# A change to a kernel

A Trainium2 kernel in raw Bass. Each change is traced through the code before it is run; then its result is given, and at the end why.

## The inputs

From the reference program:

~~~python
kernel_name = 'mk_prb_d4_jaxref_r8_e15e8f'
~~~

The reference program's inputs, by name, type and shape:

~~~text
L0_attn_x: float32 [4, 1024, 128]
L0_attn_ln_w: float32 [128]
L0_attn_ln_b: float32 [128]
L0_attn_f_inW: float32 [512, 128]
L0_attn_f_convW: float32 [256, 1, 4]
L0_attn_f_convb: float32 [256]
L0_attn_f_xprojW: float32 [40, 256]
L0_attn_f_dtW: float32 [256, 8]
L0_attn_f_dtb: float32 [256]
L0_attn_f_A_log: float32 [256, 16]
L0_attn_f_Dskip: float32 [256]
L0_attn_f_outW: float32 [128, 256]
L0_attn_b_inW: float32 [512, 128]
L0_attn_b_convW: float32 [256, 1, 4]
L0_attn_b_convb: float32 [256]
L0_attn_b_xprojW: float32 [40, 256]
L0_attn_b_dtW: float32 [256, 8]
L0_attn_b_dtb: float32 [256]
L0_attn_b_A_log: float32 [256, 16]
L0_attn_b_Dskip: float32 [256]
L0_attn_b_outW: float32 [128, 256]
L0_attn_proj_W: float32 [128, 256]
L0_attn_proj_b: float32 [128]
L0_ffn_gate_w: float32 [8, 128]
L0_ffn_gate_b: float32 [8]
L0_ffn_expert_w: float32 [8, 128, 128]
L0_ffn_expert_b: float32 [8, 128]
L1_attn_w_q: float32 [128]
L1_attn_w_k: float32 [128]
L1_attn_w_v: float32 [128]
L1_attn_w_o: float32 [128]
L1_ffn_w1: float32 [8, 512, 128]
L1_ffn_b1: float32 [8, 512]
L1_ffn_w2: float32 [8, 128, 512]
L1_ffn_b2: float32 [8, 128]
L2_attn_W_in: float32 [812, 128]
L2_attn_W_out: float32 [128, 256]
L2_attn_dt_bias: float32 [4]
L2_attn_B_bias: float32 [4, 128]
L2_attn_C_bias: float32 [4, 128]
L2_attn_B_norm_w: float32 [128]
L2_attn_C_norm_w: float32 [128]
L2_attn_D_param: float32 [4]
L2_ffn_weight: float32 [128, 128]
L2_ffn_alpha: float32 [1]
L2_ffn_bias: float32 [128]
L3_attn_W_qkv: float32 [128, 384]
L3_attn_b_qkv: float32 [384]
L3_attn_W_out: float32 [128, 128]
L3_attn_b_out: float32 [128]
L3_ffn_router_w: float32 [8, 128]
L3_ffn_w1: float32 [8, 512, 128]
L3_ffn_b1: float32 [8, 512]
L3_ffn_w2: float32 [8, 128, 512]
L3_ffn_b2: float32 [8, 128]
~~~

## The kernel

This version passes the check below. Parts that the changes do not touch are left out, as marked.

~~~python
import itertools
from contextlib import ExitStack
import numpy as np
import concourse.bass as bass
from concourse import mybir
from concourse.alu_op_type import AluOpType as ALU
ACT = mybir.ActivationFunctionType
F32 = mybir.dt.float32
BF16 = mybir.dt.bfloat16
AX_X = mybir.AxisListType.X
ds = bass.ds
P = 128
B, S, D = 4, 1024, 128
TOK = B * S
NT = TOK // P
CH = 512
# ... lines 17 to 21 left out
        self.sem = k.sem(name)
# ... lines 23 to 32 left out
        self.sem, self.base = k.step_sems[engine], k.step_base[engine]
        self.pos, self.order, self.emitted = {}, [], []
# ... lines 35 to 64 left out
class Kit:
# ... lines 66 to 68 left out
        self.nc, self.ctx, self.ins, self.out = nc, ctx, ins, out
# ... lines 70 to 72 left out
    def sem(self, name):
        return self.ctx.enter_context(self.nc.semaphore(name))
    def sb(self, name, shape, dt=F32, ctx=None):
        return (ctx or self.ctx).enter_context(self.nc.sbuf_tensor(name, shape, dt))
# ... lines 77 to 83 left out
        self.sem, self.next = k.sem(name), 0
# ... lines 85 to 93 left out
def load_stage(k):
    nc, ins = k.nc, k.ins
    k.x_tm = k.sb("x_tm", [P, NT, D])
    k.xnT = k.sb("xnT", [P, TOK])
    k.ident = k.sb("ident", [P, P])
# ... lines 99 to 101 left out
    k.ps = k.ctx.enter_context(nc.psum_tensor("ps", [P, 8, CH], F32))
    k.s_load, k.s_x = k.sem("s_load"), [k.sem(f"s_x{g}") for g in range(NT // 4)]
    steps = Steps(k, "pool", ["ones", "one", "eps", "halfpi", "zero"])
    with nc.Block() as block:
        @block.sync
        def _(sp):
            x = ins["x"].rearrange("b (j p) d -> p (b j) d", p=P)
            for g, loaded in enumerate(k.s_x):
                sp.dma_start(k.x_tm[:, g * 4:g * 4 + 4, :], x[:, g * 4:g * 4 + 4, :]).then_inc(loaded, 16)
                if g == 0:
                    sp.dma_start(k.ident[:], ins["ident"]).then_inc(k.s_load, 16)
# ... lines 113 to 131 left out
def norm_stage(k, tag, src, keep=None, loads=None):
    nc = k.nc
    with ExitStack() as ctx:
        stats = k.sb(f"{tag}_stats", [P, NT, 6], ctx=ctx)
        tmp = k.sb(f"{tag}_tmp", [P, 6, NT], ctx=ctx)
        xn = k.sb(f"{tag}_xn", [P, 2, 4, D], ctx=ctx)
# ... lines 138 to 212 left out
ITEMS = [(d, b) for d in range(2) for b in range(B)]
# ... lines 214 to 216 left out
class Marks:
    def __init__(self, k, name, names):
        self.sem, self.names, self.count = k.sem(name), names, 0
# ... lines 220 to 225 left out
def mamba_weights(k, ctx, E):
    ins = k.ins
    sb = lambda x, shape, dt=F32: k.sb("m_" + x, shape, dt, ctx=ctx)
    W = {"inz": sb("inw_z", [P, 2, DI]), "wk": E["wk"],
# ... lines 230 to 243 left out
    loads = []
# ... lines 245 to 263 left out
def front_stage(k, pad, W, loads, E, gating, rest):
    nc, ins = k.nc, k.ins
    with ExitStack() as ctx:
        sb = lambda x, shape, dt=F32: k.sb("f0_" + x, shape, dt, ctx=ctx)
# ... lines 268 to 271 left out
        rows = sb("rows", [P, 4, 4, D])
        parts, first = NT // 4, 2
        half = NT // 2
        order = [(g, kind) for g in range(parts) for kind in "ab"]
        chain = lambda h: [f"{x}{h}" for x in ("msum", "diff", "m2", "diff2", "var", "mean", "rstd", "part", "var2", "again",
                                               "both")]
        early, late = [f"w{g}{x}" for g, x in order[:2 * first]], [f"w{g}{x}" for g, x in order[2 * first:]]
# ... lines 279 to 286 left out
        with nc.Block() as block:
            @block.sync
            def _(sp):
# ... lines 290 to 301 left out
                sp.wait_ge(W["loaded"], 16 * len(loads))
            @block.vector
            def _(dve):
# ... lines 305 to 332 left out
                def normalize(n):
                    g, kind = order[n]
# ... lines 335 to 375 left out
            def _(act):
# ... lines 377 to 382 left out
                def evacuate(n):
                    g, kind = order[n]
# ... lines 385 to 422 left out
def mamba_stage(k, pad, W, E):
    nc, ins = k.nc, k.ins
    with ExitStack() as ctx:
        sb = lambda x, shape, dt=F32: k.sb("m_" + x, shape, dt, ctx=ctx)
# ... lines 427 to 438 left out
        ps = k.ps
# ... lines 440 to 476 left out
        with nc.Block() as block:
            @block.sync
            def _(sp):
# ... lines 480 to 483 left out
                for n in range(NST):
# ... lines 485 to 489 left out
                    sp.dma_start(rowB[:, n % 4, :], bc[i, s, chunk(i, x)].partition_broadcast(P)).then_inc(s_B[n % 4], 16)
# ... lines 491 to 495 left out
                    sp.dma_start(rowC[:, n % 4, :], bc[i, NS + s, chunk(i, x)].partition_broadcast(P)).then_inc(s_C[n % 4], 16)
# ... lines 497 to 506 left out
            def _(pe):
# ... lines 508 to 515 left out
                def take(bank, sem, count):
                    if reader[bank]:
                        pe.wait_ge(*reader[bank])
                    reader[bank] = (sem, count)
# ... lines 520 to 563 left out
                def project(i, x):
# ... lines 565 to 567 left out
                    first = chunk(i, x).start
# ... lines 569 to 610 left out
            def _(act):
# ... lines 612 to 623 left out
                def rows(i):
# ... lines 625 to 667 left out
                def weights(n):
# ... lines 669 to 674 left out
                def keep(n):
# ... lines 676 to 755 left out
            def _(dve):
# ... lines 757 to 778 left out
                def residual(i, x):
# ... lines 780 to 782 left out
                    first = (ITEMS[i][1] * S + chunk(i, x).start) // P
                    r = k.x_tm[:, first:first + 4, :].rearrange("p t d -> p (t d)")
                    V_LATE.done(dve.tensor_tensor(r, r, ps[:, bankP + 1 - x, :], ALU.add), f"x{x}", i)
                def scan(n):
# ... lines 787 to 796 left out
                    for c in range(HALF):
                        m = n * HALF + c
                        dve.wait_ge(decayed, m + 1)
                        first = carry[:, s, c:c + 1] if x else 0.0
                        dve.tensor_tensor_scan(time(h[:, n % NBUF, c, :]), time(ps[:, bankA + m % 3, :]),
                                               time(dBx[:, n % NBUF, c, :]), first, ALU.mult, ALU.add).then_inc(scanned, 1)
# ... lines 803 to 849 left out
def moe0_weights(k, ctx):
    ins = k.ins
    sb = lambda x, shape, dt=F32: k.sb("e0_" + x, shape, dt, ctx=ctx)
    E = {"wk": sb("conv_w", [P, 2, CONV, DI]), "eb": sb("expert_b", [P, NE]), "projb": sb("proj_b", [P, 1]),
# ... lines 854 to 859 left out
def moe0_stage(k, E, loads):
    nc = k.nc
    with ExitStack() as ctx:
        sb = lambda x, shape, dt=F32: k.sb("e0_" + x, shape, dt, ctx=ctx)
# ... lines 864 to 867 left out
        rows = sb("rows", [P, 4, 4, D])
# ... lines 869 to 871 left out
        back = lambda i: [f"x{i}", f"bn{i}"]
# ... lines 873 to 885 left out
        with nc.Block() as block:
# ... lines 887 to 890 left out
            def _(pe):
                def expert(i, e):
# ... lines 893 to 897 left out
                def back(i):
# ... lines 899 to 1016 left out
HEADS, HD = 16, D // 16
DFF = 4 * D
FT = DFF // P
HALVES = S // CH
PAIRS = [(n, m) for n in range(B) for m in range(n, B)]
NPAIR = HALVES * len(PAIRS)
PER_HALF = NE // HALVES
def expert_pieces():
    first, last = [], []
# ... lines 1026 to 1035 left out
    count = len(PAIRS)
# ... lines 1037 to 1043 left out
def layer1_weights(k, ctx):
    ins = k.ins
    sb = lambda x, shape, dt=F32: k.sb("l1_" + x, shape, dt, ctx=ctx)
    W = {"w": sb("w", [P, 4]), "head": sb("head", [P, P]), "w1": sb("w1", [P, NE, DFF]),
         "w2": sb("w2", [P, NE, FT, D]), "b1": sb("b1", [P, NE, FT]), "b2": sb("b2", [P, NE, D])}
    W["small"], W["expert"] = k.sem("l1_small"), [k.sem(f"l1_expert{e}") for e in range(NE)]
    def loads(sp):
# ... lines 1051 to 1054 left out
        for e, loaded in enumerate(W["expert"]):
            sp.dma_start(W["w1"][:, e, :], ins["L1f_w1T"][:, e, :]).then_inc(loaded, 16)
            sp.dma_start(W["w2"][:, e], ins["L1f_w2T"][:, e]).then_inc(loaded, 16)
            if e == 1:
                sp.dma_start(W["b2"][:], ins["L1f_b2"].partition_broadcast(P)).then_inc(W["small"], 16)
        sp.wait_ge(W["small"], 64)
    return W, loads
def layer1_stage(k, W, loads):
    nc = k.nc
    with ExitStack() as ctx:
        sb = lambda x, shape, dt=F32: k.sb("l1_" + x, shape, dt, ctx=ctx)
        sg, qk, head = sb("signs", [P, 4]), sb("qk", [P, 1]), W["head"]
        NPROD, NATT, NHID, NY = 6, 4, 4, 4
# ... lines 1068 to 1073 left out
        rows = sb("rows", [P, 4, B, D])
        early, late = range(PER_HALF), range(PER_HALF, NE)
# ... lines 1076 to 1078 left out
        order = [(q // len(PAIRS), *PAIRS[q % len(PAIRS)]) for q in range(NPAIR)]
# ... lines 1080 to 1103 left out
        with nc.Block() as block:
# ... lines 1105 to 1204 left out
            def _(pe):
# ... lines 1206 to 1213 left out
                def hidden(e, f):
                    if f == 0:
                        pe.wait_ge(W["expert"][e], 32)
# ... lines 1217 to 1316 left out
def mamba3_gates_stage(k, L):
    nc = k.nc
    with ExitStack() as ctx:
        sb = lambda x, shape, dt=F32: k.sb("g2_" + x, shape, dt, ctx=ctx)
# ... lines 1321 to 1327 left out
        wt, nw, keep = L["ternary"], L["norm_w"], L["keep"]
# ... lines 1329 to 1331 left out
        of = lambda *xs: [f"{x}{u}" for u in range(groups) for x in xs]
# ... lines 1333 to 1351 left out
        eight = lambda x: x.rearrange("p (g n) -> p g n", n=P)
        th_bank = lambda c: (4, 5, 0, 1, 2, 3, 4, 5)[c]
        with nc.Block() as block:
            @block.sync
            def _(sp):
                for kt in range(NTILE):
                    sp.dma_start(k.rows[kt * NSLOT:(kt + 1) * NSLOT, :], k.ins["zero_rows"]).then_inc(k.rows_zero, 16)
            @block.tensor
            def _(pe):
                def x(u):
                    if u >= 3:
                        when(pe, V, f"bcn{u - 3}")
                    if u == 2:
# ... lines 1365 to 1495 left out
                step(dve.tensor_tensor(t1[:], t1[:], t3[:], ALU.add), "sp")
# ... lines 1497 to 1563 left out
def mamba3_chunks_stage(k, L):
    nc = k.nc
    with ExitStack() as ctx:
        sb = lambda x, shape, dt=F32: k.sb("c2_" + x, shape, dt, ctx=ctx)
        xs, xns = sb("x", [P, 2, DI2]), sb("xn", [P, 2, P])
# ... lines 1569 to 1782 left out
def layer2_weights(k, ctx):
    ins, s_w = k.ins, k.sem("s_g2_weights")
    sb = lambda x, shape, dt=F32: k.sb("l2_" + x, shape, dt, ctx=ctx)
# ... lines 1786 to 1789 left out
         "keep": sb("keep", [P, NT, H2]), "alpha": sb("alpha", [P, 1])}
    def weights(sp):
        loads = [(L["winT"][:], ins["L2a_winT"]), (L["ternary"][:], ins["L2f_weightT"]),
# ... lines 1793 to 1804 left out
        sp.wait_ge(s_w, 16 * len(loads))
    return L, weights
def layer2(k, L):
    with ExitStack() as ctx:
        sb = lambda x, shape, dt=F32: k.sb("l2_" + x, shape, dt, ctx=ctx)
        L.update({x: sb(x, [P, NT, H2]) for x in ("adt", "cum", "wdiag", "v", "wb", "cend")})
        L.update(weff=sb("weff", [P, D]), winD=sb("winD", [P, H2, HP]), zs=sb("zs", [P, 2, TOK]), bc=sb("bc", [P, NT, 2 * P]),
# ... lines 1812 to 1814 left out
GH = 4
NG = HEADS // GH
NI = B * NG
QT = S // P
COMBO_Q = (0, 1, 2, 0, 1, 0)
COMBO_K = (0, 0, 0, 1, 1, 2)
NCMB = len(COMBO_Q)
RUNS = ((0, 3), (3, 2), (5, 1))
KROWS = NCMB * HD
TILES = [(qc, kt) for qc in range(S // CH) for kt in range((qc + 1) * CH // P)]
NSLOT = 256
NTILE = (2 * TOK + NE * (NSLOT - 1)) // NSLOT
ROWS = NTILE * NSLOT
SLOTS = NI + 2
HROW = (0, 64)
WIDTH = [(qc + 1) * CH - max(qc * CH, kt * P) for qc, kt in TILES]
FIRST_Q = [max(qc * CH, kt * P) for qc, kt in TILES]
DIAG = [g for g, (qc, kt) in enumerate(TILES) if kt * P >= qc * CH]
# ... lines 1833 to 1845 stand in the diff
    for t in range(QT):
        for x in range(0, (t + 1) * P, CH):
            w = min(CH, (t + 1) * P - x)
# ... lines 1849 to 1857 left out
def tiles_of(s):
    return PER_SLOT.get(s, range(0))
# ... lines 1860 to 1864 left out
def ring_tables():
    s_at, t_at = {}, {}
# ... lines 1867 to 1878 left out
    for s in range(SLOTS + 1):
        b = s - 2
        back = 0 <= b < NI
        if 0 <= s - 1 < NI:
            add(s_at, ("Z", s - 1))
        for g in range(GROUPS):
# ... lines 1885 to 1898 left out
            for i in units[1:]:
                add(s_at, ("S", s, i))
            if s == 0 and g == 0:
                add(s_at, ("C",))
            for bb, part in projected(s, g):
                project(bb, part)
            if g == 2 and b >= 1:
                add(s_at, ("X", b - 1, 1))
            if g == 6 and back:
                add(s_at, ("X", b, 0))
            if merged_batch(s) is not None and g in (4, 5):
                add(s_at, ("A", merged_batch(s), g - 4))
            if merged_batch(s) is not None and g in (8, 9):
                add(s_at, ("Y", merged_batch(s), g - 8))
    return s_at, t_at
def attn3_stage(k, R):
    nc, ins = k.nc, k.ins
    with ExitStack() as ctx:
        sb = lambda x, shape, dt=F32: k.sb("a3_" + x, shape, dt, ctx=ctx)
        qs = [sb(f"q{u}", [P, 2, S], BF16) for u in range(4)]
        ks = [sb(f"k{u}", [P, 2, S], BF16) for u in range(4)]
        constsb = sb("consts_bf16", [P, 2, 2, P], BF16)
        mx = sb("mx", [P, 2, 2, 2, QT, 2])
        m = sb("m", [P, 2, 2 * 2 * QT])
        mT, mr = sb("mT", [32, 2, P]), sb("mr", [32, 2, P])
        mp = sb("m_parts", [32, 3, P], BF16)
        pT = sb("pT", [P, 3, GH, CH])
        oT = sb("oT", [P, 2, CH])
# ... lines 1927 to 1941 stand in the diff
        work, hot, tot, incl, pos, seg, pr, cmp, m3, den, slot, tiles, ends, te = (
            spare[:, e - n:e] for e, n in zip(itertools.accumulate(sizes), sizes))
        m3 = m3.rearrange("p (r t) -> p r t", r=3)
        work, hot = (x.rearrange("p (r t e) -> p r t e", r=2, e=NE) for x in (work, hot))
# ... lines 1946 to 1960 stand in the diff
        sums_done, sums_copied = k.sem("a3_sums_done"), k.sem("a3_sums_copied")
        masked, max_done, parts = k.sem("a3_masked"), k.sem("a3_max_done"), k.sem("a3_parts")
        split, inverse, combined = k.sem("a3_split"), k.sem("a3_inverse"), k.sem("a3_combined")
# ... lines 1964 to 1972 left out
        VS = Steps(k, "dve", ["tot", "incl", "t1", "t2", "t3", "ends", "base", "excl", "off", "pos", "mine", "slot", "int",
                              "cmp", "te", "clip", "teint"])
        wide8 = lambda x: x.unsqueeze(2).to_broadcast([P, NT, NE])
        def whole(b):
            return early if b < 2 else late
# ... lines 1978 to 1983 left out
        with nc.Block() as block:
            @block.sync
            def _(sp):
# ... lines 1987 to 1992 left out
                sp.dma_start(seg, ins["segments"].partition_broadcast(P)).then_inc(s_seg, 16)
# ... lines 1994 to 2000 left out
                def stacks(c):
# ... lines 2002 to 2009 left out
                    for r in range(2):
                        for row, w in RUNS:
                            rows = slice(HROW[r] + row * HD, HROW[r] + (row + w) * HD)
                            q = R["qk"][0, c, 0:w, :, 2 * r:2 * r + 2, :].rearrange("c d h s -> (c d) (h s)") if w == 1 else \
                                R["qk"][0, c, 0:w, :, 2 * r:2 * r + 2, :].rearrange("c d h s -> (c d) h s")
                            dst = qs[u][rows].rearrange("p h s -> p (h s)") if w == 1 else qs[u][rows]
                            sp.dma_start(dst, q).then_inc(s_qk[u], 16)
                            kk = R["qk"][1, c, COMBO_K[row], :, 2 * r:2 * r + 2, :].rearrange("d h s -> d (h s)")
                            sp.dma_start(ks[u][rows].rearrange("p h s -> p (h s)"),
                                         kk.unsqueeze(0).to_broadcast([w, HD, 2 * S])).then_inc(s_qk[u], 16)
# ... lines 2020 to 2027 left out
                def load_tile(kt):
                    u = kt % 4
                    if kt >= 4:
                        sp.wait_ge(s_done, s_at["DOWN", kt - 4] + 1)
                    else:
                        sp.wait_ge(R["scattered"], 16 * 2 * NT)
                    e = sp.value_load(R["expert"][0:1, kt:kt + 1], min_val=0, max_val=NE - 1)
                    sp.dma_start(xs[:, u], R["rows"][kt * NSLOT:(kt + 1) * NSLOT, :].rearrange("(a p) d -> p a d", p=P))\
                      .then_inc(s_t[u], 16)
                    sp.dma_start(w1[:, u, :], ins["L3f_w1T"][:, ds(e, 1), :].rearrange("p a n -> p (a n)")).then_inc(s_t[u], 16)
# ... lines 2038 to 2047 stand in the diff
                for s in range(SLOTS):
                    if 0 <= s - 1 < NI:
                        maxima(s - 1)
                    if s == FIRST_SLOT - 1:
                        for kt in range(4):
                            load_tile(kt)
# ... lines 2054 to 2064 stand in the diff
                        sp.wait_ge(s_read, s_at["Y", n, u] + 1)
                        if u == 0:
                            sp.wait_ge(combined, n * 16 + 16)
                        sp.dma_start(out[:, n, 4 * u:4 * u + 4, :], k.x_tm[:, n * 8 + 4 * u:n * 8 + 4 * u + 4, :])\
                          .then_inc(s_out, 16)
                sp.wait_ge(s_out, 16 * 2 * B)
                sp.wait_ge(s_c, 64)
                sp.wait_ge(s_o, 48)
                for u in range(4):
                    sp.wait_ge(s_qk[u], 16 * 4 * len(RUNS) * NI // 4)
# ... lines 2075 to 2081 stand in the diff
                    for t in range(2) if part < 2 else ():
                        n = t_at["P", b, part, t]
                        if n >= 3:
                            pe.wait_ge(t_read, n - 2)
                        pe.matmul(k.ps[:, tbank(n), :], w[:, part, :], k.xnT[:, b * S + t * CH:b * S + t * CH + CH],
                                  start=True, stop=True).then_inc(t_done, 1)
                    if part == 2:
                        bank = take_s("V", b)
                        for t in range(QT):
                            mm = pe.matmul(k.ps[:, bank + t // 4, t % 4 * P:t % 4 * P + P],
                                           k.xnT[:, b * S + t * P:b * S + t * P + P], w[:, 2, :], start=True, stop=True)
# ... lines 2093 to 2099 left out
                def count():
                    bank = take_s("C")
                    when(pe, VR, "hots")
                    all_hot = hot.rearrange("p r t e -> p (r t e)")
                    pe.matmul(k.ps[:, bank, :], k.triu[:], all_hot, start=True, stop=True)
                    pe.matmul(k.ps[:, bank + 1, :], k.ones[:], all_hot, start=True, stop=True).then_inc(s_done, 1)
                def take_s(*key):
                    n = s_at[key]
                    if n >= 2:
                        pe.wait_ge(s_read, n - 1)
                    return sbank(n)
                def score(c, i):
# ... lines 2112 to 2117 left out
                    for j, e in enumerate(es):
                        for r in range(2):
                            rows = slice(HROW[r], HROW[r] + KROWS)
                            mm = pe.matmul(k.ps[:, bank + r, j * w:j * w + w], qs[u][rows, e, t * P:t * P + P],
                                           ks[u][rows, e, x:x + w], start=True, stop=not diag, skip_group_check=True)
                        for half in range(2 if diag else 0):
                            for r in range(2):
                                rows = slice(HROW[r], HROW[r] + 64)
# ... lines 2126 to 2129 left out
                def turn_max(c):
                    bank = take_s("Z", c)
                    pe.wait_ge(max_done, c + 1)
                    pe.transpose(k.ps[0:32, bank, 0:P], m[:, c % 2, :], k.ident[:]).then_inc(s_done, 1)
                def scoreT(c, g, i):
# ... lines 2135 to 2141 left out
                    for j, e in enumerate(es):
                        for r in range(2):
                            rows = slice(HROW[r], HROW[r] + KROWS + 3)
                            mm = pe.matmul(k.ps[:, tbank(n + r), j * w:j * w + w], ks[u][rows, e, kt * P:kt * P + P],
                                           qs[u][rows, e, q0:q0 + w], start=True, stop=True, skip_group_check=True)
                            if j == len(es) - 1:
                                mm.then_inc(t_done, 1)
                def sums(c, g):
# ... lines 2150 to 2152 left out
                    if c % NG == 0 and g == 0:
                        pe.wait_ge(s_read, s_at["V", c // NG] + 1)
                        pe.wait_ge(turned_one, 1)
                    if g in DIAG:
                        pe.wait_ge(masked, c * len(DIAG) + DIAG.index(g) + 1)
                    else:
                        pe.wait_ge(t_read, after_t(c, g))
                    for hd in range(GH):
                        mm = pe.matmul(k.ps[32 * hd:32 * hd + HD + 1, bankO, CH - w:CH], R["v"][:, c, kt, hd, :],
# ... lines 2162 to 2164 left out
                def turn_sums(c, half):
                    bank = take_s("X", c, half)
                    pe.wait_ge(sums_copied, 2 * c + half + 1)
                    for t in range(4):
                        mm = pe.transpose(k.ps[:, bank, t * P:t * P + P], oT[:, half, t * P:t * P + P], k.ident[:])
                    mm.then_inc(s_done, 1)
                def turn_rows(kt):
# ... lines 2172 to 2178 stand in the diff
                    pe.wait_ge(t_read, n - 2)
                    pe.wait_ge(s_read, s_at["XT", kt] + 1)
                    for f in range(HALF_F):
                        col = (x * HALF_F + f) * P
                        mm = pe.matmul(k.ps[:, tbank(n), f * NSLOT:(f + 1) * NSLOT], w1[:, kt % 4, col:col + P],
                                       xT[:, kt % 4, :], start=True, stop=True, skip_group_check=True)
                    mm.then_inc(t_done, 1)
                def down(kt):
                    bank = take_s("DOWN", kt)
                    pe.wait_ge(t_read, t_at["UP", kt, 1] + 1)
                    for a in range(2):
                        for f in range(FT):
                            mm = pe.matmul(k.ps[:, bank, a * P:a * P + P], h[:, kt % 4, f, a * P:a * P + P],
                                           w2[:, kt % 4, f, :], start=f == 0, stop=f == FT - 1, skip_group_check=True)
                    mm.then_inc(s_done, 1)
                def turn_out(bb, u):
                    bank = take_s("A", bb, u)
                    pe.wait_ge(s_read, s_at["X", bb * NG + NG - 1, 1] + 1)
                    for t in range(4):
                        pe.transpose(k.ps[:, bank, t * P:t * P + P],
                                     att[:, bb % 2, u * 4 + t].rearrange("p g n -> p (g n)"), k.ident[:])
                    for t in range(4):
                        mm = pe.transpose(k.ps[0:NE + 1, bank + 1, t * P:t * P + P], R["cw"][:, bb * 8 + u * 4 + t, :],
                                          k.ident[:])
                    mm.then_inc(s_done, 1)
                def out_project(bb, u):
                    bank = take_s("Y", bb, u)
                    pe.wait_ge(s_o, 48)
                    pe.wait_ge(s_read, s_at["A", bb, u] + 1)
# ... lines 2208 to 2219 left out
                for s in range(SLOTS + 1):
                    f, b = s, s - 2
                    front, back = f < NI, 0 <= b < NI
# ... lines 2223 to 2261 left out
            def _(act):
                def project(b, part):
                    f = whole(b)
                    if part < 2:
                        n, x = part, "qk"[part]
                        for t in range(2):
# ... lines 2268 to 2271 left out
                            if t == 0 and b == 2:
                                act.wait_ge(R["scattered"], 16 * 2 * NT)
                            act.activation(f[:, n, t * CH:t * CH + CH], k.ps[:, tbank(u), :], ACT.Identity,
                                           bias=bcol[:, n:n + 1], scale=(float(HD) ** -0.5, 1.0)[n]).then_inc(t_read, 1)
# ... lines 2276 to 2287 left out
                def out(c, half):
                    act.wait_ge(sums_done, c * GROUPS + (4, GROUPS)[half])
                    if c > 0:
                        act.wait_ge(s_done, s_at["X", c - 1, half] + 1)
# ... lines 2292 to 2303 left out
                def gelu(kt, x):
                    n = t_at["UP", kt, x]
                    act.wait_ge(t_done, n + 1)
                    if kt >= 4:
                        act.wait_ge(s_done, s_at["DOWN", kt - 4] + 1)
# ... lines 2309 to 2337 left out
            def _(dve):
                dve.tensor_scalar(bcol[:, 0:1], bcol[:, 0:1], float(HD) ** -0.5, None, ALU.mult).then_inc(bias_scaled, 1)
                dve.memset(k.ps[:, bankO, :], 0.0).then_inc(o_zero, 1)
                dve.memset(R["v"][:, :, :, :, HD:], 1.0).then_inc(turned_one, 1)
# ... lines 2342 to 2354 left out
                def values(b):
# ... lines 2356 to 2361 left out
                    add.then_inc(s_read, 1)
# ... lines 2363 to 2365 left out
                def route():
# ... lines 2367 to 2369 left out
                    dve.sem_inc(s_read, 1)
# ... lines 2371 to 2386 left out
                def slots():
# ... lines 2388 to 2404 left out
                    dve.sem_inc(s_read, 1)
                    step(VS, dve.tensor_tensor(pos, pos, hot.rearrange("p r t e -> p (r t) e"), ALU.mult), "mine")
                    step(VS, dve.tensor_reduce(slot, pos, AX_X, ALU.add), "slot")
                    step(VS, dve.tensor_scalar(R["slot"][:], slot, -1.0, None, ALU.add), "int")
# ... lines 2409 to 2412 left out
                    step(VS, dve.tensor_copy(R["expert"][:], te), "teint")
# ... lines 2414 to 2417 left out
                def largest(c, i):
# ... lines 2419 to 2421 left out
                    bank = arrived("S", c, i)
                    src = k.ps[:, bank:bank + 2, 0:len(es) * w].rearrange("p r (e k) -> p r e k", k=w)
                    dve.tensor_reduce(mx[:, c % 2, :, es[0]:es[0] + len(es), t, x // CH], src, AX_X, ALU.max)\
                       .then_inc(s_read, 1)
                def turned_max(c):
# ... lines 2427 to 2429 left out
                    dve.tensor_scalar(mT[:, c % 2, :], k.ps[0:32, bank, 0:P], -1.0, None, ALU.mult).then_inc(s_read, 1)
                def norm(c, half):
                    i = next(n_i)
                    bank = arrived("X", c, half)
                    o = k.ps[:, bank, :].rearrange("p (t h n) -> p t h n", t=4, h=GH)
                    if c > 0:
                        dve.wait_ge(s_read, s_at["X", c - 1, half] + 1)
                    dve.reciprocal(rs[:, half], o[:, :, :, HD]).then_inc(inverse, 1)
                    dve.wait_ge(inverse, i)
                    if c % NG == 0 and half == 0 and c >= 2 * NG:
                        dve.wait_ge(s_done, s_at["A", c // NG - 2, 1] + 1)
                    dst = att[:, c // NG % 2, half * 4:half * 4 + 4, c % NG].rearrange("p t (h n) -> p t h n", h=GH)
                    dve.tensor_tensor(dst, o[:, :, :, 0:HD], rs[:, half].unsqueeze(3).to_broadcast([P, 4, GH, HD]),
                                      ALU.mult).then_inc(s_read, 1)
                def rows_turned(kt):
# ... lines 2445 to 2456 stand in the diff
                        dve.wait_ge(s_done, s_at["Y", bb - 1, u] + 1)
                    dve.tensor_copy(aT[:, u, :], k.ps[:, bank, :])
                    dve.tensor_copy(cT[:, u, :], k.ps[0:NE + 1, bank + 1, :]).then_inc(s_read, 1)
                def residual(bb, u):
                    bank = arrived("Y", bb, u)
                    x = k.x_tm[:, bb * 8 + u * 4:bb * 8 + u * 4 + 4, :].rearrange("p t d -> p (t d)")
                    if last.get(bb * 8):
                        dve.wait_ge(*last[bb * 8])
# ... lines 2465 to 2471 stand in the diff
                        for j in range(n * 8, n * 8 + 8):
# ... lines 2473 to 2479 stand in the diff
                rest(0)
                rest_low(0)
                route()
                values(0)
                dve.wait_ge(mx_zero, 1)
                for s in range(SLOTS + 1):
                    first, b = s, s - 2
                    bb = merged_batch(s)
                    if 0 <= s - 1 < NI:
                        turned_max(s - 1)
                    for g in range(GROUPS):
                        units = range(sum(SHARE[:g]), sum(SHARE[:g + 1])) if first < NI else ()
                        for i in units[:1]:
                            largest(first, i)
                        for j, kt in enumerate(tiles_of(s)):
# ... lines 2495 to 2498 left out
                        for i in units[1:]:
                            largest(first, i)
# ... lines 2501 to 2511 left out
                        if g == 6 and 0 <= b < NI:
                            norm(b, 0)
                        if bb is not None and g in (4, 5):
# ... lines 2515 to 2528 stand in the diff
                    for r in range(2):
                        pool.memset(ks[u][HROW[r] + 32:HROW[r] + 64, :, :], 1.0).then_inc(ready, 1)
                        pool.wait_ge(ready, 2 * u + r + 1)
                pool.wait_ge(s_c, 64)
                pool.tensor_copy(constsb[:], consts[:]).then_inc(ready, 1)
                n_p = itertools.count(1)
                def split_max(c):
# ... lines 2536 to 2541 left out
                    if c >= 2:
                        pool.wait_ge(masked, (c - 1) * len(DIAG))
                    pool.wait_ge(s_read, s_at["Z", c] + 1)
# ... lines 2545 to 2550 left out
                    pool.tensor_copy(mp[:, 2, :], mr[:, 1, :]).then_inc(parts, 1)
                def causal(c, g):
                    pool.wait_ge(t_read, after_t(c, g))
# ... lines 2554 to 2568 stand in the diff
                    if 0 <= s - 1 < NI:
                        split_max(s - 1)
                    if s < 2:
                        for i in range(4 if s == 0 else 0, len(SU)):
                            pool.wait_ge(s_read, s_at["S", s, i] + 1)
                            scatter(1)
                    if s >= 2:
                        pool.wait_ge(parts, min(s, NI))
# ... lines 2577 to 2595 stand in the diff
    with ExitStack() as ctx:
# ... lines 2597 to 2605 stand in the diff
        ins, s_w = k.ins, k.sem("l3_weights")
        def weights(sp):
# ... lines 2608 to 2619 stand in the diff
    f = np.float32
    return {"ident": np.eye(P, dtype=f), "triu": (i[:, None] <= i[None, :]).astype(f),
            "maskneg": np.where(i[:, None] > i[None, :], f(NEG), f(0)),
            "maskneg_q": np.where(i[:, None] < i[None, :], f(NEG), f(0)),
            "strict": (i[:, None] < i[None, :]).astype(f),
            "shift": (i[:, None] == i[None, :] + 1).astype(f),
# ... lines 2626 to 2632 stand in the diff
    for d in "fb":
        g = lambda q: a[f"L0a_{d}_{q}"]
        w.update({f"L0a_{d}_inWT": g("inW").T, f"L0a_{d}_convW": g("convW")[:, 0, :].T,
                  f"L0a_{d}_xprojT": g("xprojW").T, f"L0a_{d}_dtWT": g("dtW").T,
# ... lines 2637 to 2643 left out
    w["L1a_w"] = np.stack([a[f"L1a_w_{q}"] for q in "qkvo"])
# ... lines 2645 to 2650 left out
    w["L2a_norm_w"] = np.stack([a["L2a_B_norm_w"], a["L2a_C_norm_w"]])
    w["L2a_head_bias"] = np.stack([a["L2a_B_bias"], a["L2a_C_bias"]])
# ... lines 2653 to 2656 left out
    w["L3a_wqkv"] = np.stack([turn(wq[:, 0]), turn(wq[:, 1]), wq[:, 2].reshape(D, D)], axis=1)
    w["L3a_bqkv"] = np.stack([turn(bq[0]), turn(bq[1]), bq[2].reshape(D)])
# ... lines 2659 to 2664 left out
    w["L0a_ln"] = np.stack([a["L0a_ln_w"], a["L0a_ln_b"]])
    return w
def layers012(k):
    with ExitStack() as outer:
        E, rest = moe0_weights(k, outer)
        with ExitStack() as ctx:
            pad = k.sb("pad", [P, B * ROW], ctx=ctx)
            W, loads = mamba_weights(k, ctx, E)
            gating = [(E["gw"], k.ins["L0f_gateT"]), (E["gb"], k.ins["L0f_gate_b"].partition_broadcast(P)),
                      (E["iota"], k.ins["iota"].partition_broadcast(P))]
            front_stage(k, pad, W, loads, E, gating, rest)
            mamba_stage(k, pad, W, E)
        with ExitStack() as mid:
            L, weights = layer2_weights(k, mid)
            with ExitStack() as ctx:
                W, loads = layer1_weights(k, ctx)
                moe0_stage(k, E, loads)
                layer1_stage(k, W, weights)
            layer2(k, L)
# ... lines 2684 to 2690 stand in the diff
        layer3(k)
def host_arrays(inputs):
    a = {n.replace("_attn_", "a_").replace("_ffn_", "f_"): np.asarray(v) for n, v in inputs.items()}
    t = {"x": a["L0a_x"]}
    return {n: np.ascontiguousarray(v) for n, v in {**t, **layouts(a), **constants()}.items()}
def kernel(**inputs):
# ... lines 2697 to 2700 left out
    ins = {n: nc.dram_tensor(f"in_{n}", a.shape, mybir.dt.from_np(a.dtype), kind="ExternalInput").ap()
           for n, a in arrays.items()}
    out = nc.dram_tensor("out", (B, S, D), F32, kind="ExternalOutput").ap()
# ... lines 2704 to 2706 left out
~~~

## The check

Each version is built for the chip and then run in the instruction-level simulator with its race detector on. The run must end, and the outputs must be finite and agree with the reference within bounds. A version can fail by a data race, a semaphore race, a deadlock, NaN or inf, wrong values, a read of memory that it has not written, or a refusal by the build. The simulator fills memory that was never written with NaN and refuses most reads of bytes that still belong to an earlier tile.

## Change 1, to the kernel above

~~~diff
--- before.py
+++ after.py
@@ -1833,13 +1833,15 @@
 GROUPS = len(TILES)
 SHARE = (2, 2, 1, 1, 2, 2, 2, 2, 2, 2, 1, 1)
 BURST = 4
-FIRST_SLOT, LAST_SLOT = 3, 12
+FIRST_SLOT, LAST_SLOT = 3, 16
 PROJECT = {1: 1, 5: 2, 9: 3}
 PARTS = 7
 PER_SLOT = {s: range((s - FIRST_SLOT) * NTILE // (LAST_SLOT + 1 - FIRST_SLOT),
                      (s + 1 - FIRST_SLOT) * NTILE // (LAST_SLOT + 1 - FIRST_SLOT))
             for s in range(FIRST_SLOT, LAST_SLOT + 1)}
-GATHER = {LAST_SLOT + 1 + n: n for n in range(B)}
+COMBINE = {6: 0, 8: 1, 10: 2, 11: 3}
+ROW_W = D + 1
+NY = 6
 SCATTER = (2, 2, 2, 2, 4, 4, 4, 4, 2, 1, 1, 0)
 HALF_F = FT // 2
 def score_units():
@@ -1927,15 +1929,18 @@
         rs = sb("rs", [P, 2, 4, GH])
         att = sb("att", [P, 2, QT, NG, GH * HD])
         w1, w2, b1 = sb("w1", [P, 4, DFF]), sb("w2", [P, 4, FT, D]), sb("b1", [P, 4, FT])
-        xs, xT = sb("xs", [P, 4, 2, D]), sb("xT", [P, 4, NSLOT])
-        h, ys = sb("h", [P, 4, FT, NSLOT]), sb("y", [P, 2, 2, D])
-        consts = xs[:, 0:2]
+        xs, xT = sb("xs", [P, 4, 2, ROW_W]), sb("xT", [P, 4, NSLOT])
+        h = sb("h", [P, 4, FT, NSLOT])
+        consts = xs[:, 0:2, :, 0:D]
         wo, b2 = sb("w_out", [P, D]), sb("b2", [NE + 1, D])
         aT, cT = sb("aT", [P, 2, CH]), sb("cT", [NE + 1, 2, CH])
         w, bcol, bv = R["w"], R["bcol"], R["bv"]
         gw, iota, kk = R["gw"], R["iota"], R["kk"]
         early = w2[:].rearrange("p a f d -> p (a f d)").rearrange("p (n s) -> p n s", n=2)
-        late = R["xn"][:, 0:2 * QT, :].rearrange("p t d -> p (t d)").rearrange("p (n s) -> p n s", n=2)
+        flat_xn = R["xn"][:].rearrange("p t d -> p (t d)")
+        late = flat_xn[:, 0:2 * S].rearrange("p (n s) -> p n s", n=2)
+        ys = flat_xn[:, 2 * S:2 * S + NY * 2 * D].rearrange("p (n a d) -> p n a d", n=NY, a=2)
+        got = flat_xn[:, 0:4 * S].rearrange("p (m r j d) -> p m r j d", m=2, r=2, d=D)
         part_of = [sb(f"part{n}", [P, 3, S], BF16) for n in range(2)]
         spare = h[:].rearrange("p a f n -> p (a f n)")
         sizes = [2 * NT * NE] * 6 + [NT * NE, NTILE * NE, 3 * NT, NT, 2 * NT, NE, NE, NTILE]
@@ -1946,15 +1951,15 @@
         tot, incl = (x.rearrange("p (e n) -> p e n", e=NE) for x in (tot, incl))
         pos = pos.rearrange("p (n e) -> p n e", e=NE)
         pr, cmp = pr.rearrange("p (t e) -> p t e", e=NE), cmp.rearrange("p (t e) -> p t e", e=NE)
-        got = R["xn"]
         bankO, bankT, bankS = 0, 1, 4
         s_at, t_at = ring_tables()
         s_c, s_o = k.sem("a3_consts"), k.sem("a3_out_weights")
         s_qk = [k.sem(f"a3_stacks{u}") for u in range(4)]
         s_m = [k.sem(f"a3_max{u}") for u in range(4)]
         s_t = [k.sem(f"a3_tile{u}") for u in range(4)]
-        s_y = [k.sem(f"a3_y_stored{u}") for u in range(2)]
-        s_g = [k.sem(f"a3_gathered{u}") for u in range(2)]
+        s_y = [k.sem(f"a3_y_put{u}") for u in range(NY)]
+        s_g = [k.sem(f"a3_back{u}") for u in range(2)]
+        numbered = k.sem("a3_rows_numbered")
         ready = k.sem("a3_constants_ready")
         s_done, s_read = k.sem("a3_scores_done"), k.sem("a3_scores_read")
         t_done, t_read = k.sem("a3_turned_done"), k.sem("a3_turned_read")
@@ -2038,10 +2043,13 @@
                     sp.dma_start(b1[:, u, :], ins["L3f_b1T"][:, ds(e, 1), :].rearrange("p a t -> p (a t)")).then_inc(s_t[u], 16)
                     sp.dma_start(w2[:, u, :, :], ins["L3f_w2T"][:, ds(e, 1), :, :].rearrange("p a t n -> p (a t) n"))\
                       .then_inc(s_t[u], 16)
-                def store_tile(kt):
-                    sp.wait_ge(s_read, s_at["DOWN", kt] + 1)
-                    sp.dma_start(R["out_rows"][kt * NSLOT:(kt + 1) * NSLOT, :].rearrange("(a p) d -> p a d", p=P),
-                                 ys[:, kt % 2]).then_inc(s_y[kt % 2], 16)
+                def bring(n):
+                    if n >= 2:
+                        sp.wait_ge(combined, (n - 1) * 16)
+                    for r in range(2):
+                        first = r * TOK + n * S
+                        sp.dma_start(got[:, n % 2, r], R["out_rows"][first:first + S, :].rearrange("(j p) d -> p j d", p=P))\
+                          .then_inc(s_g[n % 2], 16)
                 store(0)
                 for c in range(3):
                     stacks(c)
@@ -2054,11 +2062,14 @@
                     for kt in tiles_of(s):
                         if kt + 4 < NTILE:
                             load_tile(kt + 4)
-                        store_tile(kt)
                     if s in PROJECT:
                         store(PROJECT[s])
                     if 3 <= s + 2 < NI:
                         stacks(s + 2)
+                for u in range(NY):
+                    sp.wait_ge(s_y[u], 32 * len(range(u, NTILE, NY)))
+                for n in range(B):
+                    bring(n)
                 out = k.out.rearrange("b (j p) d -> p b j d", p=P)
                 for n in range(B):
                     for u in range(2):
@@ -2075,7 +2086,7 @@
                     sp.wait_ge(s_m[u], 16 * 6 * NI // 4)
                     sp.wait_ge(s_t[u], 16 * 4 * len(range(u, NTILE, 4)))
                 for u in range(2):
-                    sp.wait_ge(s_y[u], 16 * len(range(u, NTILE, 2)))
+                    sp.wait_ge(s_g[u], 16 * 2 * 2)
             @block.tensor
             def _(pe):
                 def project(b, part):
@@ -2172,7 +2183,7 @@
                     bank = take_s("XT", kt)
                     pe.wait_ge(s_t[kt % 4], 16 * 4 * (kt // 4 + 1))
                     for a in range(2):
-                        mm = pe.transpose(k.ps[:, bank, a * P:a * P + P], xs[:, kt % 4, a, :], k.ident[:])
+                        mm = pe.transpose(k.ps[:, bank, a * P:a * P + P], xs[:, kt % 4, a, 0:D], k.ident[:])
                     mm.then_inc(s_done, 1)
                 def up(kt, x):
                     n = t_at["UP", kt, x]
@@ -2445,12 +2456,13 @@
                     bank = arrived("XT", kt)
                     if kt >= 4:
                         dve.wait_ge(t_done, t_at["UP", kt - 4, 1] + 1)
+                    dve.tensor_copy(R["back"][:, 2 * kt:2 * kt + 2], xs[:, kt % 4, :, D])
                     dve.tensor_copy(xT[:, kt % 4, :], k.ps[:, bank, 0:NSLOT]).then_inc(s_read, 1)
                 def down_done(kt):
                     bank = arrived("DOWN", kt)
-                    if kt >= 2:
-                        dve.wait_ge(s_y[kt % 2], 16 * (kt // 2))
-                    dve.tensor_copy(ys[:, kt % 2].rearrange("p a d -> p (a d)"), k.ps[:, bank, 0:2 * D]).then_inc(s_read, 1)
+                    if kt >= NY:
+                        dve.wait_ge(s_y[kt % NY], 32 * (kt // NY))
+                    dve.tensor_copy(ys[:, kt % NY].rearrange("p a d -> p (a d)"), k.ps[:, bank, 0:2 * D]).then_inc(s_read, 1)
                 def out_turned(bb, u):
                     bank = arrived("A", bb, u)
                     if bb > 0:
@@ -2465,7 +2477,7 @@
                     dve.tensor_tensor(x, x, k.ps[:, bank, :], ALU.add).then_inc(s_read, 1)
                     last[bb * 8] = (s_read, s_at["Y", bb, u] + 1)
                 def combine(n):
-                    dve.wait_ge(s_g[n % 2], 16 * 2 * 8 * (n // 2 + 1))
+                    dve.wait_ge(s_g[n % 2], 16 * 2 * (n // 2 + 1))
                     for r in range(2):
                         if r == 0 and last.get(n * 8):
                             dve.wait_ge(*last[n * 8])
@@ -2473,7 +2485,7 @@
                             if r == 1:
                                 dve.wait_ge(combined, n * 16 + j - n * 8 + 1)
                             x = k.x_tm[:, j, :]
-                            dve.scalar_tensor_tensor(out=x, in0=got[:, (n % 2) * 16 + r * 8 + j - n * 8, :],
+                            dve.scalar_tensor_tensor(out=x, in0=got[:, n % 2, r, j - n * 8, :],
                                                      scalar=R["cwr"][:, r, j:j + 1], in1=x, op0=ALU.mult, op1=ALU.add)\
                                .then_inc(combined, 1)
                     last[n * 8] = (combined, n * 16 + 16)
@@ -2515,14 +2527,14 @@
                             out_turned(bb, g - 4)
                         if bb is not None and g in (8, 9):
                             residual(bb, g - 8)
+                        if s == SLOTS - 1 and g in COMBINE:
+                            combine(COMBINE[g])
                     if first < NI:
                         dve.wait_ge(s_read, s_at["S", first, len(SU) - 1] + 1)
                         if first >= 2:
                             dve.wait_ge(s_done, s_at["Z", first - 2] + 1)
                         dve.tensor_reduce(m[:, first % 2, :], mx[:, first % 2].rearrange("p r e t x -> p (r e t) x"),
                                           AX_X, ALU.max).then_inc(max_done, 1)
-                    if s - 1 in GATHER:
-                        combine(GATHER[s - 1])
             @block.gpsimd
             def _(pool):
                 for u in range(4):
@@ -2554,15 +2566,24 @@
                     tri = pT[:, g % 3, :, 0:P]
                     pool.affine_select(out=tri, in_=tri, pattern=[[0, GH], [1, P]], base=0, channel_multiplier=-1,
                                        compare_op=ALU.is_ge, fill=0.0).then_inc(masked, 1)
-                def gather(n, j, r):
-                    pool.indirect_dma_start(got[:, (n % 2) * 16 + r * 8 + j, :], None, R["out_rows"],
-                                            bass.IndirectOffsetOnAxis(ap=R["slot"][:, r * NT + n * 8 + j:r * NT + n * 8 + j + 1],
-                                                                      axis=0)).then_inc(s_g[n % 2], 16)
-                scattering, gathering = itertools.count(), itertools.count()
+                def put(kt):
+                    pool.wait_ge(s_read, s_at["DOWN", kt] + 1)
+                    for a in range(2):
+                        pool.indirect_dma_start(R["out_rows"], bass.IndirectOffsetOnAxis(
+                            ap=R["back"][:, 2 * kt + a:2 * kt + a + 1], axis=0), ys[:, kt % NY, a, :], None)\
+                            .then_inc(s_y[kt % NY], 16)
+                scattering = itertools.count()
                 def scatter(times):
                     for n in itertools.islice(scattering, times):
+                        if n == NT:
+                            pool.wait_ge(R["scattered"], 16 * NT)
+                            pool.tensor_scalar(R["xn"][:, :, D], R["xn"][:, :, D], float(TOK), None, ALU.add)\
+                                .then_inc(numbered, 1)
+                            pool.wait_ge(numbered, 2)
                         pool.indirect_dma_start(R["rows"], bass.IndirectOffsetOnAxis(ap=R["slot"][:, n:n + 1], axis=0),
                                                 R["xn"][:, n % NT, :], None).then_inc(R["scattered"], 16)
+                pool.tensor_copy(R["xn"][:, :, D], R["ids"][:]).then_inc(numbered, 1)
+                pool.wait_ge(numbered, 1)
                 pool.wait_ge(k.rows_zero, 16 * NTILE)
                 when(pool, VS, "int")
                 for s in range(SLOTS):
@@ -2577,19 +2598,16 @@
                         for g in range(GROUPS):
                             if g in DIAG:
                                 causal(s - 2, g)
-                            elif s == 2 or s in GATHER:
+                            elif s == 2:
                                 pool.wait_ge(t_read, after_t(s - 2, g))
                             if s == 2:
                                 scatter(SCATTER[g])
-                            if s in GATHER:
-                                n = GATHER[s]
-                                if n == 0 and g == 0:
-                                    for u in range(2):
-                                        pool.wait_ge(s_y[u], 16 * len(range(u, NTILE, 2)))
-                                if n >= 2 and g == 0:
-                                    pool.wait_ge(combined, (n - 1) * 16)
-                                for x in itertools.islice(gathering, 1 if g in DIAG else 2):
-                                    gather(n, x % 16 // 2, x % 2)
+                            for j, kt in enumerate(tiles_of(s - 1)):
+                                if g == 4 + j and s < LAST_SLOT + 1:
+                                    put(kt)
+                            for j, kt in enumerate(tiles_of(s)):
+                                if g == 8 + j and s == LAST_SLOT:
+                                    put(kt)
         for x in (VR, VS):
             x.close()
 def layer3(k):
@@ -2597,9 +2615,10 @@
         dram = lambda x, shape, dt=F32: k.nc.dram_tensor(x, shape, dt, kind="Internal").ap()
         sb = lambda x, shape, dt=F32: k.sb("l3_" + x, shape, dt, ctx=ctx)
         R = {"qk": dram("qk_parts", (2, NI, 3, HD, GH, S), BF16), "rows": k.rows,
-             "out_rows": dram("expert_out", (ROWS, D)), "v": sb("v", [P, NI, QT, GH, HD + 1]), "xn": sb("xn", [P, NT, D]),
+             "out_rows": dram("expert_out", (2 * TOK + NSLOT, D)), "v": sb("v", [P, NI, QT, GH, HD + 1]), "xn": sb("xn", [P, NT, ROW_W]),
              "cw": sb("cw", [P, NT, NE + 1]), "cwr": sb("cwr", [P, 2, NT]),
-             "slot": sb("slot", [P, 2 * NT], mybir.dt.uint32), "expert": sb("expert", [P, NTILE], mybir.dt.int32),
+             "slot": sb("slot", [P, 2 * NT], mybir.dt.uint32), "ids": sb("ids", [P, NT]),
+             "back": sb("back", [P, 2 * NTILE], mybir.dt.uint32), "expert": sb("expert", [P, NTILE], mybir.dt.int32),
              "w": sb("wqkv", [P, 3, P]), "bcol": sb("bias", [P, 2]), "bv": sb("bias_v", [P, P]),
              "gw": sb("router", [P, NE]), "iota": sb("iota", [P, NE]), "kk": sb("tile_numbers", [P, NTILE]),
              "scattered": k.sem("l3_scattered")}
@@ -2608,12 +2627,12 @@
             loads = [(R["w"][:], ins["L3a_wqkv"]), (R["bcol"][:], ins["L3a_bqkv"][0:2, :].rearrange("r p -> p r")),
                      (R["bv"][:], ins["L3a_bqkv"][2, :].partition_broadcast(P)), (R["gw"][:], ins["L3f_routerT"]),
                      (R["iota"][:], ins["iota"].partition_broadcast(P)),
-                     (R["kk"][:], ins["tile_numbers"].partition_broadcast(P))]
+                     (R["kk"][:], ins["tile_numbers"].partition_broadcast(P)), (R["ids"][:], ins["token_ids"])]
             with k.nc.allow_non_contiguous_dma(reason="two columns"):
                 for dst, src in loads:
                     sp.dma_start(dst, src).then_inc(s_w, 16)
             sp.wait_ge(s_w, 16 * len(loads))
-        norm_stage(k, "n3", k.x_tm, keep=R["xn"], loads=weights)
+        norm_stage(k, "n3", k.x_tm, keep=R["xn"][:, :, 0:D], loads=weights)
         attn3_stage(k, R)
 def constants():
     i = np.arange(P)
@@ -2626,7 +2645,8 @@
             "corner": ((i[:, None] == 0) & (i[None, :] == P - 1)).astype(f),
             "keep": np.repeat((np.arange(NT) % CPB != CPB - 1)[:, None], H2, axis=1).astype(f), "iota": (np.arange(8) - 8).astype(f),
             "segments": np.tile((np.arange(2 * NT) > 0).astype(f), NE), "tile_numbers": np.arange(NTILE).astype(f),
-            "zero_rows": np.zeros((NSLOT, D), f),
+            "zero_rows": np.concatenate([np.zeros((NSLOT, D), f), 2 * TOK + np.arange(NSLOT, dtype=f)[:, None]], axis=1),
+            "token_ids": (np.arange(NT)[None, :] * P + i[:, None]).astype(f),
             "head_blocks": (i[:, None] // 8 == i[None, :] // 8).astype(f)}
 def layouts(a):
     w = {}
@@ -2684,7 +2704,7 @@
 def build(nc, ins, out):
     with ExitStack() as ctx:
         k = Kit(nc, ctx, ins, out)
-        k.rows = nc.dram_tensor("expert_rows", (ROWS, D), F32, kind="Internal").ap()
+        k.rows = nc.dram_tensor("expert_rows", (ROWS, ROW_W), F32, kind="Internal").ap()
         k.rows_zero = k.sem("rows_zero")
         load_stage(k)
         layers012(k)
~~~

### Trace

1. Hunks in order.
 - Constants: `LAST_SLOT` goes from 12 to 16, `GATHER` becomes `COMBINE`, and `ROW_W = D + 1` and `NY = 6` are new.
 - attn3 buffers: `xs` widens to 129 columns. `ys` and `got` become views of `R["xn"]`, and `consts` a strided view of `xs`.
 - Semaphores: six `s_y`, two `s_g`, one `numbered`.
 - SP: `store_tile` goes, `bring` comes, and the final waits change.
 - PE: the transpose reads `0:D`.
 - DVE: a copy into `R["back"]`, a six-deep `ys`, new `combine` waits, and a new place for `combine`.
 - Pool: `put` replaces `gather`, and row numbers go into column D of `xn`.
 - layer3, constants and build: `out_rows` has 8448 rows, plus `ids`, `back`, numbered `zero_rows`, and wider `rows`.

2. Sizes. `NT` = 32, `TOK` = 4096, and NE = 8 from `iota`, so `NTILE` = (8192 + 2040)//256 = 39 and `ROWS` = 9984. A partition of `xn` holds 32·129 = 4128 elements. `late` is 0:2048, `ys` is 2048:3584 and `got` is 0:4096, so every view fits. Space: `y` frees 2048 bytes; `xn`, `xs`, `ids` and `back` add 128 + 32 + 128 + 312. The growth during the norm stage is small.

3. Are the row numbers right? `token_ids` gives 128·column + p, matching how `x_tm` lays out tokens. Pool copies `ids` into column D, increments `numbered` to 1 and waits for it. The weights stage waits for the `ids` load with `sp.wait_ge(s_w, 16 * len(loads))`. Scatters 0 to 31 carry ids 0 to 4095. At n = 32 Pool waits for `R["scattered"]` at 512, which needs all 32 earlier DMAs in full, because no later scatter has been issued. It then adds 4096 and waits for `numbered` 2. The in-place edit cannot reach a DMA still reading. All integers here are exact in fp32.

4. Does the scatter count still reach 64? `SHARE` sums to 20, so s = 0 issues 16 and s = 1 issues 20; `SCATTER` sums to 28. The total is 64. The n = 32 wait falls at s = 1, i = 16, and depends only on DMAs already issued.

5. Who writes `back` before `put` reads it? `rows_turned` copies `xs[:, kt % 4, :, D]` just before the copy that increments `s_read` for XT. `arrived("XT", kt)` follows the PE transposes, which waited for `s_t`, so column D has been loaded. `put(kt)` waits for `s_read` at DOWN kt, which comes later on DVE. Reuse of `xs` by `load_tile(kt + 4)` waits for DOWN kt on PE, itself behind `up`, which waits for XT to be read. That access is ordered. The cast to uint32 is between SBUF operands and legal.

6. `ys` aliases bytes that scatters read. The first `down_done(0)` needs tile 0, whose load waits `sp.wait_ge(R["scattered"], 16 * 2 * NT)`, so the alias is safe. For reuse, kt = 6 waits `s_y[0]` at 32, and two DMAs of 16 make 32. kt = 38 waits `s_y[2]` at 192, the count from kt = 2, 8, 14, 20, 26 and 32. No later round can be in flight, so the count cannot be met early.

7. Are all tiles put, and can the ring stall? Slot starts are 0, 2, 5, 8, 11, 13, ..., 33, 36, 39 over slots 3 to 16, with at most three tiles per slot. Slots 3 to 15 are put one slot later at g = 4 + j; slot 16 (tiles 36 to 38) is put at s = 16, g = 8 to 10. DVE's kt = 6 in slot 5 needs put(0) from Pool slot 4; kt = 10 in slot 6 needs put(4) from Pool slot 5. Pool stays at least one slot ahead there. The same-slot puts of 36 to 38 depend on where PE issues DOWN relative to groups 9 to 11, which are masked by Pool. Those loops are left out, so this stays undecided.

8. `bring`: SP waits for each `s_y[u]` at its full total, so rows 0 to 8191 have landed and every `ys` byte has been read before `got` overwrites that area. `bring(2)` waits for `combined` 16 and `bring(3)` for 32. `combine` for n = 0 and 1 comes at DVE slot 17, g = 6 and 8, ahead of n = 2 and 3. Each wait on `s_g[n % 2]` is 32 then 64, and the second pair is issued only after the first was consumed. The `bring` DMAs are HWDGE and have no cast. No cycle appears.

9. `combine` against `residual`: both update `x_tm`, and both consult `last`. If `combine(3)` comes first, `residual(3, 0)` waits for `combined` 64. The output store waits for Y and for `combined`. The order is complete.

10. Where do padding slots go? Each tile of `rows` starts as `zero_rows`, whose column D is 8192 + slot. Within one `put` DMA the 128 targets are distinct, so the repeated-index hazard inside a single DMA is avoided. Across tiles the same 256 numbers recur. There are 9984 − 8192 = 1792 padding slots for 256 dump rows, so by counting several tiles must name the same dump row. For instance, slot 255 of two experts' partly filled last tiles both name row 8447.

11. Is anything placed between such writes? `put(kt)` waits only for `s_read` at DOWN kt, then issues two indirect DMAs. The only waits on `s_y` are DVE's for kt − 6 and SP's final ones. Tiles up to five apart can therefore have no completion wait between their puts. put(36) and put(37), for example, use `s_y[0]` and `s_y[1]`, and nothing waits on the first before the second is issued. In the Trainium skill's DMA page, two DMAs through one engine or queue are not ordered in their writes, and only a completion semaphore orders them. Trailing all-padding tiles, where present, name exactly the same rows, and such pairs may be adjacent.

12. Does that alter the output? `bring` reads rows 0 to 8191 only, so whichever dump write lands last is never seen. Values stay right. The check, however, names DRAM accesses that nothing orders as a failure. The older scatter into `rows` had no such overlap, since each slot held one token, so that code passing does not clear this one.

13. Weighing. Numbering, aliases, ring counts and final waits close on printed lines. The fault found is unordered writes from different `put` DMAs to the same rows 8192 to 8447 of `expert_out`. It is harmless to values but is a write-write race. The undecided place is the Pool wait for DOWN 36 to 38 within slot 16. The forecast is a data race in DRAM, with doubt over whether indirect targets are compared row by row; if they are not, a pass is likely.

Verdict before the run: it fails with a data race (chance of passing: 45 in 100).

### Result

The version failed with a data race.

~~~text
RaceCondition: Single-core race (core 0)
WRITE(expert_out) without proper synchronization with prior op WRITE(expert_out) that updates a3_y_put3 to 16, but this WRITE only waited on a3_y_put3 >= 0. Both are SDMA packets (numbered per (queue, engine) ring, over the whole run, in the order their producers registered them): prior is packet #70 on SWDGE queue 0 (qPoolDynamic) engine 15; current is packet #78 on SWDGE queue 0 (qPoolDynamic) engine 15: same ring (engine 15), but no packet from #70 up to (not including) #78 carries DMB or WB, and a bit on the later packet itself orders nothing before it. Remedy: DMB or WB on the earlier pac [cut]
Prior Instruction I-23660 :  PL DMACopy out=[dt.float32@expert_out_set:[[128, 8448], [1, 128]]] in=[dt.float32@l3_xn_set+2816:[[4128, 128], [1, 128]], dt.uint32@l3_back_set+6:[[78, 128], [1, 1]], R[Pool_last_index_23658]] queue=qPoolDynamic mode=Copy oob_is_err=True cce_op=AluOpType.bypass single_packet=False ant_dge_precooked=False  update:S[a3_y_put3]+=16
Current Instruction I-23717 :  PL DMACopy out=[dt.float32@expert_out_set:[[128, 8448], [1, 128]]] in=[dt.float32@l3_xn_set+2304:[[4128, 128], [1, 128]], dt.uint32@l3_back_set+14:[[78, 128], [1, 1]], R[Pool_last_index_23715]] queue=qPoolDynamic mode=Copy oob_is_err=True cce_op=AluOpType.bypass single_packet=False ant_dge_precooked=False  update:S[a3_y_put1]+=16
~~~

## Trying a fix

Steps 10 and 11 found it. `l3_back_set+6` and `l3_xn_set+2816` are prior `put(3)` with a = 0 (`a3_y_put3`); `+14` and `+2304` are current `put(7)` with a = 0 (`a3_y_put1`). Both write shared dump rows in `expert_out` unordered. The remedy text is cut. Giving every padding slot its own row needs no new wait.

~~~diff
--- before.py
+++ after.py
@@ -1356,5 +1356,6 @@
             def _(sp):
                 for kt in range(NTILE):
-                    sp.dma_start(k.rows[kt * NSLOT:(kt + 1) * NSLOT, :], k.ins["zero_rows"]).then_inc(k.rows_zero, 16)
+                    sp.dma_start(k.rows[kt * NSLOT:(kt + 1) * NSLOT, :],
+                                 k.ins["zero_rows"][kt * NSLOT:(kt + 1) * NSLOT, :]).then_inc(k.rows_zero, 16)
             @block.tensor
             def _(pe):
@@ -2616,5 +2617,5 @@
         sb = lambda x, shape, dt=F32: k.sb("l3_" + x, shape, dt, ctx=ctx)
         R = {"qk": dram("qk_parts", (2, NI, 3, HD, GH, S), BF16), "rows": k.rows,
-             "out_rows": dram("expert_out", (2 * TOK + NSLOT, D)), "v": sb("v", [P, NI, QT, GH, HD + 1]), "xn": sb("xn", [P, NT, ROW_W]),
+             "out_rows": dram("expert_out", (2 * TOK + ROWS, D)), "v": sb("v", [P, NI, QT, GH, HD + 1]), "xn": sb("xn", [P, NT, ROW_W]),
              "cw": sb("cw", [P, NT, NE + 1]), "cwr": sb("cwr", [P, 2, NT]),
              "slot": sb("slot", [P, 2 * NT], mybir.dt.uint32), "ids": sb("ids", [P, NT]),
@@ -2646,5 +2647,5 @@
             "keep": np.repeat((np.arange(NT) % CPB != CPB - 1)[:, None], H2, axis=1).astype(f), "iota": (np.arange(8) - 8).astype(f),
             "segments": np.tile((np.arange(2 * NT) > 0).astype(f), NE), "tile_numbers": np.arange(NTILE).astype(f),
-            "zero_rows": np.concatenate([np.zeros((NSLOT, D), f), 2 * TOK + np.arange(NSLOT, dtype=f)[:, None]], axis=1),
+            "zero_rows": np.concatenate([np.zeros((ROWS, D), f), 2 * TOK + np.arange(ROWS, dtype=f)[:, None]], axis=1),
             "token_ids": (np.arange(NT)[None, :] * P + i[:, None]).astype(f),
             "head_blocks": (i[:, None] // 8 == i[None, :] // 8).astype(f)}
~~~

Padding slot i of the 9984 now names row 8192 + i, at most 18175, inside the 18176 rows of `expert_out` and exact in fp32. Token rows stay 0 to 8191, so all targets across the `put` DMAs differ. Only DRAM grows, and every semaphore count stays. The message's tiles 3 and 7, rather than 0 and 1, suggest a comparison by row. What remains is a hidden second fault, chiefly the waits of puts 36 to 38 in slot 16. Chance of passing: 82 in 100.

The patched version passed the check.

The run confirms that distinct padding rows end the race and that no second fault shows, the waits of tiles 36 to 38 included; it was not run on a chip. The patch cures the fault with no added order. It gives up the small dump area: `expert_out` grows from 8448 to 18176 rows and `zero_rows` from 256 to 9984. No other place shows the slip, and no run tested a hunk alone.

## Why change 1 failed

The rule comes from the message and the Trainium skill's DMA page: sharing a ring does not order two writes, so DMAs that may name the same row need a completion wait between them or different rows. Before the change, `store_tile` gave each tile its own row range. On a chip the failing version should do no harm (not run): `bring` reads only rows 0 to 8191, so the order of dump writes is not seen.

The trace in hindsight. Steps 10 and 11 decided it. The reported pair, tiles 3 and 7, is four apart, within the five that step 11 allows. The trace's own examples, put(36) with put(37) and slot 255, are not the reported pair but are the same kind of overlap.

The slot starts, the 64 scatters and the `s_y` totals hold on a recount.

Step 13 doubted whether indirect targets are compared row by row. The patched version passes with distinct rows under the same ordering, so in the simulator they are. The doubt in step 7 about tiles 36 to 38 rested on left-out PE loops; the patched version leaves that schedule alone and its run ends, which settles it for the simulator.

To carry over. When a scatter sends padding rows to a shared dump area, check that no two DMAs without a completion wait between them can name the same row, even if nobody reads it: the race detector objects to the writes themselves.
